# Rescheduling the tail of the second attention and the start of the expert stage: PE, DVE and ACT order, the waits that guard the shared transpose bank, and the place of the block-list scratch

A Trainium2 kernel in raw Bass, reviewed for correctness before it was run.

## The reference

~~~python
import numpy as np
import jax
import jax.numpy as jnp
def _softmax(x, axis=-1):
    return jax.nn.softmax(x, axis=axis)
def _gelu(x):
    return jax.nn.gelu(x, approximate=True)
def _silu(x):
    return jax.nn.silu(x)
def _sigmoid(x):
    return jax.nn.sigmoid(x)
def _layernorm(x, axis=-1, eps=1e-05):
    m = jnp.mean(x, axis=axis, keepdims=True)
    v = jnp.var(x, axis=axis, keepdims=True)
    return (x - m) / jnp.sqrt(v + eps)
def _scatter_add(tgt, idx, src, axis=0):
    return tgt.at[idx].add(src)
def _segment_sum(src, seg, n):
    return jax.ops.segment_sum(src, seg, n)
kernel_name = 'mk_perceiver_d1_seqx_r2_88ca54'
def setup_inputs(seed: int=0):
    np.random.seed(seed)
    _w = jnp.asarray
    def _rec_inputs():
        import jax
        import jax.numpy as jnp
        _rk = jax.random.key(seed)
        x = -0.0003929 + 0.9999 * jax.random.normal(jax.random.fold_in(_rk, 1), (8, 64, 512), jnp.float32)
        _lenS = 64 - jax.random.randint(jax.random.fold_in(_rk, 7), (8,), 0, max(1, 64 // 4) + 1, jnp.int32)
        _lenS2 = 512 - jax.random.randint(jax.random.fold_in(_rk, 8), (8,), 0, max(1, 512 // 4) + 1, jnp.int32)
        _ctx_1024P = jax.random.normal(jax.random.fold_in(_rk, 11), (8, 16, 512), jnp.float32)
        _ctx_1024c = jax.random.dirichlet(jax.random.fold_in(_rk, 511), 0.3 * jnp.ones((16,), jnp.float32), (8, 512))
        _ctx_1024t = jnp.einsum('bsk,bkd->bsd', _ctx_1024c, _ctx_1024P)
        _ctx_1024t = _ctx_1024t * jax.lax.rsqrt(jnp.mean(jnp.square(_ctx_1024t)) + 1e-12) * 0.953939
        ctx_1024 = -1.39393e-06 + 0.999914 * (_ctx_1024t + 0.3 * jax.random.normal(jax.random.fold_in(_rk, 611), (8, 512, 512), jnp.float32))
        return (x, ctx_1024)
    x, ctx_1024 = _rec_inputs()
    def _L0_xattn_setup():
        import jax, jax.numpy as jnp
        import numpy as np
        B, C_LEN, Q_LEN, D = (8, 1024, 256, 512)
        key = jax.random.key(seed)
        ks = jax.random.split(key, 10)
        scale = 1.0 / np.sqrt(D)
        return {'c': jax.random.normal(ks[0], (B, C_LEN, D), dtype=jnp.float32), 'q': jax.random.normal(ks[1], (B, Q_LEN, D), dtype=jnp.float32), 'w_cq': jax.random.normal(ks[2], (D,), dtype=jnp.float32) * scale, 'b_cq': jax.random.normal(ks[3], (), dtype=jnp.float32) * scale, 'w_c': jax.random.normal(ks[4], (D,), dtype=jnp.float32) * scale, 'b_c': jax.random.normal(ks[5], (), dtype=jnp.float32) * scale, 'w_q': jax.random.normal(ks[6], (D,), dtype=jnp.float32) * scale, 'b_q': jax.random.normal(ks[7], (), dtype=jnp.float32) * scale, 'W_l': jax.random.normal(ks[8], (D, 4 * D), dtype=jnp.float32) * (1.0 / np.sqrt(4 * D)), 'b_l': jax.random.normal(ks[9], (D,), dtype=jnp.float32) * (1.0 / np.sqrt(4 * D))}
    _L0_xattn_all = _L0_xattn_setup()
    _L0_xattn_in = {k: v for k, v in _L0_xattn_all.items() if k in ('w_cq', 'b_cq', 'w_c', 'b_c', 'w_q', 'b_q', 'W_l', 'b_l')}
    del _L0_xattn_all
    def _L0_attn_setup():
        import jax, jax.numpy as jnp
        import numpy as np
        import math
        D_MODEL = 512
        NUM_HEADS = 16
        HEAD_DIM = D_MODEL // NUM_HEADS
        B, S = (2, 1024)
        def _causal_attn(q, k, v):
            scale = 1.0 / math.sqrt(q.shape[-1])
            scores = jnp.einsum('bthd,bshd->bhts', q, k) * scale
            t = q.shape[1]
            mask = jnp.tril(jnp.ones((t, t), dtype=bool))
            scores = jnp.where(mask, scores, -jnp.inf)
            attn = jax.nn.softmax(scores, axis=-1)
            return jnp.einsum('bhts,bshd->bthd', attn, v)
        key = jax.random.key(seed)
        ks = jax.random.split(key, 7)
        sc = 0.02
        return {'x': jax.random.normal(ks[0], (B, S, D_MODEL), dtype=jnp.float32), 'Wqkv_w': jax.random.normal(ks[1], (3 * D_MODEL, D_MODEL), dtype=jnp.float32) * sc, 'Wqkv_b': jnp.zeros((3 * D_MODEL,), dtype=jnp.float32), 'conv_w': jax.random.normal(ks[2], (D_MODEL, D_MODEL, 3), dtype=jnp.float32) * sc, 'conv_b': jnp.zeros((D_MODEL,), dtype=jnp.float32), 'out_w': jax.random.normal(ks[3], (D_MODEL, D_MODEL), dtype=jnp.float32) * sc, 'out_b': jnp.zeros((D_MODEL,), dtype=jnp.float32)}
    _L0_attn_all = _L0_attn_setup()
    _L0_attn_in = {k: v for k, v in _L0_attn_all.items() if k in ('Wqkv_w', 'Wqkv_b', 'conv_w', 'conv_b', 'out_w', 'out_b')}
    del _L0_attn_all
    def _L0_ffn_setup():
        import jax, jax.numpy as jnp
        import numpy as np
        B, S, D, E, F = (2, 512, 512, 14, 1024)
        key = jax.random.key(seed)
        k0, k1, k2, k3 = jax.random.split(key, 4)
        h = jax.random.normal(k0, (B, S, D), jnp.float32)
        gate_w = jax.random.normal(k1, (E, D), jnp.float32) * 0.02
        w1 = jax.random.normal(k2, (E, D, F), jnp.float32) * (1.0 / np.sqrt(D).astype(np.float32))
        b1 = jnp.zeros((E, F), jnp.float32)
        w2 = jax.random.normal(k3, (E, F, D), jnp.float32) * (1.0 / np.sqrt(F).astype(np.float32))
        b2 = jnp.zeros((E, D), jnp.float32)
        return {'h': h, 'gate_w': gate_w, 'w1': w1, 'b1': b1, 'w2': w2, 'b2': b2}
    _L0_ffn_all = _L0_ffn_setup()
    _L0_ffn_in = {k: v for k, v in _L0_ffn_all.items() if k in ('gate_w', 'w1', 'b1', 'w2', 'b2')}
    del _L0_ffn_all
    return {'x': x, 'ctx_1024': ctx_1024, 'L0_xattn_w_cq': _L0_xattn_in['w_cq'], 'L0_xattn_b_cq': _L0_xattn_in['b_cq'], 'L0_xattn_w_c': _L0_xattn_in['w_c'], 'L0_xattn_b_c': _L0_xattn_in['b_c'], 'L0_xattn_w_q': _L0_xattn_in['w_q'], 'L0_xattn_b_q': _L0_xattn_in['b_q'], 'L0_xattn_W_l': _L0_xattn_in['W_l'], 'L0_xattn_b_l': _L0_xattn_in['b_l'], 'L0_attn_Wqkv_w': _L0_attn_in['Wqkv_w'], 'L0_attn_Wqkv_b': _L0_attn_in['Wqkv_b'], 'L0_attn_conv_w': _L0_attn_in['conv_w'], 'L0_attn_conv_b': _L0_attn_in['conv_b'], 'L0_attn_out_w': _L0_attn_in['out_w'], 'L0_attn_out_b': _L0_attn_in['out_b'], 'L0_ffn_gate_w': _L0_ffn_in['gate_w'], 'L0_ffn_w1': _L0_ffn_in['w1'], 'L0_ffn_b1': _L0_ffn_in['b1'], 'L0_ffn_w2': _L0_ffn_in['w2'], 'L0_ffn_b2': _L0_ffn_in['b2']}
def reference(x, ctx_1024, L0_xattn_w_cq, L0_xattn_b_cq, L0_xattn_w_c, L0_xattn_b_c, L0_xattn_w_q, L0_xattn_b_q, L0_xattn_W_l, L0_xattn_b_l, L0_attn_Wqkv_w, L0_attn_Wqkv_b, L0_attn_conv_w, L0_attn_conv_b, L0_attn_out_w, L0_attn_out_b, L0_ffn_gate_w, L0_ffn_w1, L0_ffn_b1, L0_ffn_w2, L0_ffn_b2):
    import jax
    import jax.numpy as jnp
    def _L0_xattn_ref(c, q, w_cq, b_cq, w_c, b_c, w_q, b_q, W_l, b_l):
        import jax, jax.numpy as jnp
        import numpy as np
        B, C_LEN, Q_LEN, D = (8, 1024, 256, 512)
        cq = jnp.einsum('bcd,bqd,d->bcq', c, q, w_cq) + b_cq
        s = (c @ w_c + b_c)[:, :, None] + (q @ w_q + b_q)[:, None, :] + cq
        a = jax.nn.softmax(s, axis=2)
        c2q_att = jnp.einsum('bcq,bqd->bcd', a, q)
        b_att = jax.nn.softmax(jnp.max(s, axis=2), axis=1)
        q2c_att = jnp.einsum('bc,bcd->bd', b_att, c)[:, None, :]
        x = jnp.concatenate([c, c2q_att, c * c2q_att, c * q2c_att], axis=-1)
        z = x @ W_l.T + b_l
        return z
    def _L0_attn_ref(x, Wqkv_w, Wqkv_b, conv_w, conv_b, out_w, out_b):
        import jax, jax.numpy as jnp
        import numpy as np
        import math
        D_MODEL = 512
        NUM_HEADS = 16
        HEAD_DIM = D_MODEL // NUM_HEADS
        B, S = (2, 1024)
        def _causal_attn(q, k, v):
            scale = 1.0 / math.sqrt(q.shape[-1])
            scores = jnp.einsum('bthd,bshd->bhts', q, k) * scale
            t = q.shape[1]
            mask = jnp.tril(jnp.ones((t, t), dtype=bool))
            scores = jnp.where(mask, scores, -jnp.inf)
            attn = jax.nn.softmax(scores, axis=-1)
            return jnp.einsum('bhts,bshd->bthd', attn, v)
        b, s, d = x.shape
        qkv = x @ Wqkv_w.T + Wqkv_b
        qkv = qkv.reshape(b, s, 3, NUM_HEADS, HEAD_DIM)
        q, k, v = (qkv[:, :, 0], qkv[:, :, 1], qkv[:, :, 2])
        ctx = _causal_attn(q, k, v)
        ctx_c = ctx.reshape(b, s, d).transpose(0, 2, 1)
        conv_out = jax.lax.conv_general_dilated(ctx_c, conv_w, window_strides=(1,), padding=[(1, 1)], dimension_numbers=('NCH', 'OIH', 'NCH')) + conv_b[None, :, None]
        q2 = conv_out.transpose(0, 2, 1).reshape(b, s, NUM_HEADS, HEAD_DIM)
        ctx2 = _causal_attn(q2, k, v)
        out = ctx2.reshape(b, s, d) @ out_w.T + out_b
        return out
    def _L0_ffn_ref(h, gate_w, w1, b1, w2, b2):
        import jax, jax.numpy as jnp
        import numpy as np
        B, S, D, E, F = (2, 512, 512, 14, 1024)
        Bb, Ss, Dd = h.shape
        x = h.reshape(Bb * Ss, Dd)
        logits = x @ gate_w.T
        probs = jax.nn.softmax(logits, axis=-1)
        top2_p, top2_i = jax.lax.top_k(probs, 2)
        w = top2_p / jnp.maximum(top2_p.sum(-1, keepdims=True), 1e-10)
        hh = jnp.einsum('nd,edf->nef', x, w1) + b1
        hh = jax.nn.gelu(hh, approximate=False)
        all_out = jnp.einsum('nef,efd->ned', hh, w2) + b2
        n = jnp.arange(x.shape[0])
        out0 = all_out[n, top2_i[:, 0]]
        out1 = all_out[n, top2_i[:, 1]]
        moe_out = w[:, 0:1] * out0 + w[:, 1:2] * out1
        result = jnp.clip(x + moe_out, -100.0, 100.0).reshape(Bb, Ss, Dd)
        return result
    x = x + _L0_xattn_ref(_layernorm(x, axis=-1), ctx_1024, L0_xattn_w_cq, L0_xattn_b_cq, L0_xattn_w_c, L0_xattn_b_c, L0_xattn_w_q, L0_xattn_b_q, L0_xattn_W_l, L0_xattn_b_l)
    x = x + _L0_attn_ref(_layernorm(x, axis=-1), L0_attn_Wqkv_w, L0_attn_Wqkv_b, L0_attn_conv_w, L0_attn_conv_b, L0_attn_out_w, L0_attn_out_b)
    x = x + _L0_ffn_ref(_layernorm(x, axis=-1), L0_ffn_gate_w, L0_ffn_w1, L0_ffn_b1, L0_ffn_w2, L0_ffn_b2)
    return x
_drawn_inputs = setup_inputs
def setup_inputs(seed=0):
    import zlib
    import numpy as np
    out = dict(_drawn_inputs(seed))
    spreads = {'L0_attn_Wqkv_b': (0.0, 0.1),
     'L0_attn_conv_b': (0.0, 2.0),
     'L0_attn_out_b': (0.0, 0.1),
     'L0_ffn_b1': (0.0, 0.372),
     'L0_ffn_b2': (0.0, 0.1)}
    factors = {'L0_attn_conv_w': 6.044}
    for name, (base, spread) in spreads.items():
        noise = np.random.default_rng([zlib.crc32(name.encode()), seed]).standard_normal(out[name].shape)
        drawn = base * np.exp(spread * noise) if base else spread * noise
        out[name] = jnp.asarray(drawn.astype(out[name].dtype))
    for name, factor in factors.items():
        out[name] = (out[name] * factor).astype(out[name].dtype)
    return out
~~~

## The kernel before

This version passed the check below.

Parts that the change does not touch are left out, as marked.

~~~python
from contextlib import ExitStack
import concourse.bass as bass
from concourse import mybir
F32 = mybir.dt.float32
F32R = mybir.dt.float32r
I32 = mybir.dt.int32
U32 = mybir.dt.uint32
BF16 = mybir.dt.bfloat16
ALU = mybir.AluOpType
ACT = mybir.ActivationFunctionType
AX = mybir.AxisListType
P = 128
B, S = 8, 64
D = 512
Q = 512
KT = D // P
N = B * S
NT = N // P
H, DH = 16, 32
HR = P // DH
E, F = 14, 1024
FT = F // P
MAX_BLOCKS = E + (2 * N - 1) // P + 1
OVER = MAX_BLOCKS - E
MORE = N // P - 1
ROW_BLOCKS = E + E * MORE + 1
EPS = 1e-5
MASKED = -1e30
CLIP = 100.0
CONSTS = 9
ROWS3 = 64 + E
SCORE_PARAMS = 4
PARAMS = 8
Q2C = 300
SCALE = float(DH) ** -0.5
def perceiver_kernel(nc, t, out):
    ctx = ExitStack()
    with ctx:
        def sb(name, shape, dt=F32):
            return ctx.enter_context(nc.sbuf_tensor(name, shape, dt))
        def overlaid(name, rounded_name, shape):
            with nc.sbuf_tensor(name, shape, F32) as plain:
                pass
            return plain, sb(rounded_name, shape, F32R)
        def sem(name):
            return ctx.enter_context(nc.semaphore(name))
        rows_dram = nc.dram_tensor("rows_dram", [ROW_BLOCKS * P, D], F32).ap()
# ... lines 48 to 50 left out
        before = sb("before", [P, P])
        expert_row_i = sb("expert_row_i", [P, E], I32); over_row_i = sb("over_row_i", [P, OVER], I32)
        causal = sb("causal", [P, S])
        eps = sb("eps", [P, 1])
        ident_bf = sb("ident_bf", [P, P], BF16); zero_bf = sb("zero_bf", [P, P], BF16)
        causal_bf = sb("causal_bf", [P, 8, S], BF16)
        expert_row = sb("expert_row", [P, E])
        over_row = sb("over_row", [P, OVER])
        slot_row = before
        wcq = sb("wcq", [P, KT]); wq = sb("wq", [P, KT]); wc = sb("wc", [P, KT])
# ... lines 61 to 70 left out
        w1, w1_lo = overlaid("w1", "w1_lo", [P, 2, KT * F])
        w2, w2_lo = overlaid("w2", "w2_lo", [P, 2, FT * D])
        wl = w2[:, :, :].rearrange("p a (k n) -> p (a k) n", n=D)
        w1_tiles = w1[:, :, :].rearrange("p a (k n) -> p (a k) n", n=D)
# ... lines 75 to 94 left out
        last_w, last_wT = (c_flat[:, at:at + 1024].rearrange("p (i t s) -> p i t s", i=2, t=NT) for at in (0, 1024))
        A2, A2r = overlaid("A2", "A2r", [P, 3 * KT * N + KT * B * (S + 2)])
        zero_rows = A2[:, 7680:8192]
        cwT = A2[:, 0:2048].rearrange("p (k n) -> p k n", k=KT)
        c2qT, ccT, cqT = (A2[:, at:at + D].rearrange("p (k n) -> p k n", k=KT) for at in (2048, 2560, 3072))
        parts = A2r[:, 3584:7680].rearrange("p (q a n) -> p q a n", q=4, a=2).rearrange(
            "p q a (k n) -> p q a k n", k=KT)
# ... lines 102 to 106 left out
        PAIR = KT * B // 2 * (S + 2)
# ... lines 108 to 110 left out
        CONV_ORDER = (2, 0, 1)
        conv_hi = (q_hi, k_hi, cn_hi)
        conv_lo = w1_lo[:, :, :].rearrange("p a (k n) -> p (a k) n", n=D)[:, KT:4 * KT, :]
        sco = w2[:, 1, 2048:4096].rearrange("p (u r k) -> p u r k", u=2, k=S)
        prb = A2[:, 2048:4096].rearrange("p (u r k) -> p u r k", u=2, k=S)
        prT = A2[:, 4096:6144].rearrange("p (u c n) -> p u c n", u=2, n=P)
        xg = A2[:, 0:1024].rearrange("p (u d) -> p u d", u=2)
        hpre = A2[:, 2048:3072]
        hT = A2[:, 3072:5120].rearrange("p (u f n) -> p u f n", u=2, f=FT)
        ysb = A2[:, 5120:6144].rearrange("p (u d) -> p u d", u=2)
        att_f, att_r = overlaid("att_f", "att_r", [P, 2 * Q])
        att = att_f[:, 0:Q]
        attT = att_f[:, Q:2 * Q].rearrange("p (k n) -> p k n", k=KT); c2q = sb("c2q", [P, D])
        slot_row_i = c2q[:, 0:P].bitcast(I32)
        over_e, over_r = (c2q[:, at:at + E * MORE] for at in (2 * P, 2 * P + P // 2))
        over_e_i, over_r_i = over_e.bitcast(I32), over_r.bitcast(I32)
        st = sb("st", [P, NT, 6]); mv = sb("mv", [P, NT, 2])
# ... lines 128 to 139 left out
        sel = sb("sel", [P, NT, E], BF16); sel_before = sb("sel_before", [P, NT, E], BF16)
        offset = sb("offset", [P, E]); beyond = sb("beyond", [P, E]); level = sb("level", [P, MORE])
        more = sb("more", [P, E, MORE]); made = sb("made", [P, E, MORE]); far = sb("far", [P, E])
        slot = sb("slot", [P, E])
        slot_c = sb("slot_c", [P, 2, E]); key = sb("key", [P, E, MORE]); base_slot = sb("base_slot", [P, 2])
        slot_k = sb("slot_k", [P, 2, NT]); slot_i = sb("slot_i", [P, 2, NT], I32)
        rank = sb("rank", [P, 2]); rel, inb, ww = (sb(v, [P, 2, 2, NT]) for v in ("rel", "inb", "ww")); lpos = sb("lpos", [P, 2, NT]); lw = sb("lw", [P, 2, NT]); wgot = sb("wgot", [P, 2, NT])
        G = 3 * FT // 4
        CH = G // 2
        c_hi_all = c_hi[:, :, :].rearrange("p k n -> p (k n)")
        w2_hi = [[A2r[:, 6144:7168], A2r[:, 7168:8192], wqkv_lo_flat[:, 4096:5120]],
                 [c_hi_all[:, 0:1024], c_hi_all[:, 1024:2048], wqkv_lo_flat[:, 5120:6144]]]
        h_hi = [v[:, 0:G * P].rearrange("p (f n) -> p f n", f=G) for v in (A2r[:, 1024:2048], att_r[:, :])]
        h_lo = A2r[:, 3072:5120].rearrange("p (u f n) -> p u f n", u=2, f=FT)[:, :, 0:G, :]
        c_hi_flat = c_hi[:, :, :].rearrange("p k n -> p (k n)")
        c_raw_flat = c_raw[:, :, :].rearrange("p k n -> p (k n)")
        ahead = [[wqkv_lo_flat[:, 0:F], wqkv_lo_flat[:, F:2 * F], A2r[:, 0:F], A2r[:, F:2 * F]],
                 [c_hi_flat[:, 0:F], c_hi_flat[:, F:2 * F],
                  w1_lo[:, 1, 2 * F:3 * F], w1_lo[:, 1, 3 * F:4 * F]]]
        ahead_raw = [[wqkv_flat[:, 0:F], wqkv_flat[:, F:2 * F], A2[:, 0:F], A2[:, F:2 * F]],
                     [c_raw_flat[:, 0:F], c_raw_flat[:, F:2 * F],
                      w1[:, 1, 2 * F:3 * F], w1[:, 1, 3 * F:4 * F]]]
        ahead_hi = [[wqkv_lo_flat[:, (2 + k) * F:(3 + k) * F] for k in range(KT)],
                    [w1_lo[:, 0, 0:F], w1_lo[:, 0, F:2 * F], w1_hi[:, 1, 2 * F:3 * F], w1_hi[:, 1, 3 * F:4 * F]]]
        wsel3 = att_f[:, 0:NT * ROWS3].rearrange("p (t e) -> p t e", t=NT)
        spread_rows = (attT[:, :, :], att[:, :].rearrange("p (t n) -> p t n", t=NT))
        slots_c = A2[:, 4096:4096 + 2 * (NT - 1) * E].rearrange("p (c t e) -> p c t e", c=2, t=NT - 1)
        bm, bv = (A2[:, at:at + OVER * E * MORE].rearrange("p (o i) -> p o i", o=OVER) for at in (4096, 4608))
        cnt = c2q[:, 3 * P:3 * P + NT * 2 * E].rearrange("p (t e) -> p t e", t=NT)
        blk_f = sb("blk_f", [P, 2, MAX_BLOCKS]); blk_i = sb("blk_i", [P, 2, MAX_BLOCKS], I32)
        steps = sb("steps", [P, 4])
        np_f = sb("np_f", [P, 4]); np_s = sb("np_s", [P, 2]); pairs_i = sb("pairs_i", [P, 2], I32)
        b1_sb = sb("b1_sb", [P, 2, FT])
        banks = ctx.enter_context(nc.psum_tensor("banks", [P, 8, 512], F32))
        pb = [banks[:, i, :] for i in range(8)]
        Z = pb[0:4]
        SC, TR, CQ, MI = pb[4:8]
        FB, PT, TB, PS, PO = pb[0:2], pb[2:4], pb[4], banks[:, 5:7, :], pb[7]
        LG = pb[6][:, 0:E]
        CNT = pb[5]
        HALF = (pb[4][:, 0:D // 2], pb[5][:, 0:D // 2])
        HP, HT, XT, YP = (pb[0:2], pb[2:4]), pb[4:6], pb[6], pb[7]
        XF = pb[2:4]
        x_in = [sem(f"x_in{n}") for n in range(NT)]
        qkv_high, qk_low, c_low = map(sem, ("qkv_high", "qk_low", "c_low"))
        wl_high, wl_low = sem("wl_high"), sem("wl_low")
        part_high = [sem(f"part_high{q}") for q in range(4)]; part_low = [sem(f"part_low{q}") for q in range(4)]
        conv_high, conv_low, pool_low, o_low = map(sem, ("conv_high", "conv_low", "pool_low", "o_low"))
        part_taken = sem("part_taken")
# ... lines 189 to 197 left out
        normed, var_ready, root_ready = sem("normed"), sem("var_ready"), sem("root_ready")
        cT_psum, cT_ready, cw_ready = sem("cT_psum"), sem("cT_ready"), sem("cw_ready")
        s_psum, nmax_ready, exp_done, r_psum = map(sem, ("s_psum", "nmax_ready", "exp_done", "r_psum"))
        aT_psum, aT_ready, cq_psum, c2q_ready = map(sem, ("aT_psum", "aT_ready", "cq_psum", "c2q_ready"))
# ... lines 202 to 209 left out
        hrec_ready, pr_ready, pT_psum, pT_ready = map(sem, ("hrec_ready", "pr_ready", "pT_psum", "pT_ready"))
        o_psum, o_ready, out_psum, out_taken = map(sem, ("o_psum", "o_ready", "out_psum", "out_taken"))
        lg_psum, lg_taken, lexp_done = map(sem, ("lg_psum", "lg_taken", "lexp_done"))
        top_ready = sem("top_ready")
# ... lines 214 to 241 left out
        BEFORE = [("qk", 0, f) for f in range(0, 2 * KT, 2)]
        FILLS = BEFORE + [("v", 0), ("qk", 1, 0), ("qk", 1, 2), ("qk", 1, 4), ("qk", 1, 6),
# ... lines 244 to 250 left out
        def pieces(part, n):
            return parts_ahead[:, n - 1] if part == 0 and n else parts[:, part]
        def source(part, n):
            return (cT[:, :, tile(n)], c2qT, ccT, cqT)[part]
# ... lines 255 to 261 left out
        WL_ORDER = (0, 3, 1, 2)
# ... lines 263 to 270 left out
        def _(sp):
# ... lines 272 to 314 left out
            sp.dma_start(wqkv_flat[:, 0:2 * F].rearrange("p (k f) -> p k f", k=2), first[0][:, 0:2]).then_inc(ahead_in[0], 16)
            sp.dma_start(A2[:, 0:2 * F].rearrange("p (k f) -> p k f", k=2), first[0][:, 2:4]).then_inc(ahead_in[1], 16)
            sp.dma_start(c_raw_flat.rearrange("p (k f) -> p k f", k=2), first[1][:, 0:2]).then_inc(ahead_in[2], 16)
            sp.wait_ge(filled, len(FILLS))
# ... lines 319 to 378 left out
        def _(act):
# ... lines 380 to 387 left out
            def copy_cT(l, n):
                act.wait_ge(cT_psum, NT * l + n + 1)
                nc.scalar.activation((c_hi if l == 1 else cT)[:, :, tile(n)], turn_bank(l, n)[:, :].rearrange(
                    "p (k n) -> p k n", k=KT), ACT.Copy).then_inc(cT_ready, 1)
            def widen_first():
                act.wait_ge(widths_in, 32)
                act.wait_ge(cT_ready, 1)
                for k in range(KT):
                    nc.scalar.activation(cwT[:, k, tile(0)], cT[:, k, tile(0)], ACT.Identity, bias=wq[:, k:k + 1],
# ... lines 397 to 400 left out
            def high_part(part, n):
                if part == 0:
                    act.wait_ge(cT_ready, n + 1)
                elif part == 1:
                    act.wait_ge(c2qT_ready, n + 1)
# ... lines 406 to 594 left out
            for n in range(NT):
                exp_logits(n)
            def gelu(b, u, loaded, first=False):
                act.wait_ge(hT_psum, b + 1)
                for f in range(FT):
                    if f == 0:
                        act.wait_ge(b1_in[u], loaded)
                    ins = nc.scalar.activation(hT[:, u, f, :], HT[f // 4][:, tile(f % 4)], ACT.Gelu,
                                               bias=b1_sb[:, u, f:f + 1])
                    if f == G - 1 and not first:
                        ins.then_inc(gelu_half, 1)
                ins.then_inc(gelu_done, 1)
# ... lines 607 to 610 left out
                act.wait_ge(w2_in[u], loaded)
                for i in range(CH):
                    at = slice(2 * i * D, 2 * (i + 1) * D)
                    nc.scalar.activation(w2_hi[u][i], w2[:, u, at], ACT.Copy).then_inc(w2_high, 1)
            def store_first(b, u):
                act.wait_ge(y_taken, b + 2)
                act.dma_start(rows_dram[b * P:(b + 1) * P, :], ysb[:, u, :]).then_inc(y_free[u], 16)
            def store_y(b, u, turn=None):
                row = rows_of(act, b)
                if turn is not None:
                    act.wait_ge(y_psum, b + 3)
                    act.wait_ge(y_free[u], 16 * turn)
                    nc.scalar.activation(ysb[:, u, :], YP[:, :], ACT.Copy).then_inc(y_taken, 1)
                act.wait_ge(y_taken, b + 2)
                act.dma_start(rows_dram.rearrange("(b p) d -> b p d", p=P)[bass.ds(row, 1)]
                              .rearrange("o p d -> p (o d)"), ysb[:, u, :]).then_inc(y_free[u], 16)
            split_hi(0, next_in[0], 16, range(2, KT))
            gelu(0, 0, 16, True)
            split_hi(0, w1_in[0], 16, range(2))
            split_hi(1, next_in[1], 16, range(2))
            act.wait_ge(scattered, 16 * 2 * NT)
            store_first(0, 0)
            gelu(1, 1, 16, True)
            for count, n in ((gelu_half, 2), (h_high, 2), (w2_high, 2 * CH)):
                act.sem_inc(count, n)
            split_hi(1, w1_in[1], 16, range(2, KT))
            store_first(1, 1)
            high_w2(2, 0, 32)
            gelu(2, 0, 32)
            pairs = pair_count(act)
            with act.Fori(2, pairs) as i:
                for u in range(2):
                    split_hi(u, w1_in[u], 16 * i, range(KT))
                    if u == 0:
                        high_w2(2 * i - 1, 1, 16 * i)
                    else:
                        high_w2(2 * i, 0, 16 * i + 16)
                    store_y(2 * i - 2 + u, u, i)
                    if u == 0:
                        gelu(2 * i - 1, 1, 16 * i)
                    else:
                        gelu(2 * i, 0, 16 * i + 16)
            last = act.value_load(pairs_i[0:1, 1:2], min_val=E // 2 - 1, max_val=MAX_BLOCKS // 2 - 1)
            gelu(2 * last + 1, 1, 16 * last + 16, True)
            act.wait_ge(y_free[1], 16 * last + 16)
            for c in range(2):
# ... lines 657 to 663 left out
        def _(pool):
# ... lines 665 to 683 left out
            pool.wait_ge(consts, CONSTS - 1)
            nc.gpsimd.iota(over_row_i[:, :], pattern=[[1, OVER]], base=1, channel_multiplier=0).then_inc(consts, 1)
            nc.gpsimd.memset(zero_rows, 0.0).then_inc(zero_made, 1)
            nc.gpsimd.memset(b2_r[:, :].bitcast(F32), 0.0).then_inc(zero_made, 1)
# ... lines 688 to 711 left out
            nc.gpsimd.iota(slot_row_i, pattern=[[1, P]], base=1, channel_multiplier=0).then_inc(slot_row_made, 1)
            nc.gpsimd.iota(over_e_i, pattern=[[1, E], [0, MORE]], base=0, channel_multiplier=0).then_inc(slot_row_made, 1)
            nc.gpsimd.iota(over_r_i, pattern=[[-1, E * MORE]], base=E * MORE, channel_multiplier=0).then_inc(slot_row_made, 1)
            for side in (0, S + 1):
                nc.gpsimd.memset(o_lo[0][:, :, :, side:side + 1].bitcast(F32), 0.0).then_inc(pads_ready, 1)
# ... lines 717 to 751 left out
        def _(dve):
# ... lines 753 to 800 left out
            def widen(n):
                dve.wait_ge(cT_ready, n + 1)
                for k in range(KT):
                    nc.vector.tensor_scalar(cwT[:, k, tile(n)], cT[:, k, tile(n)], wcq[:, k:k + 1], wq[:, k:k + 1],
# ... lines 805 to 870 left out
            def low_c(n):
                dve.wait_ge(cT_ready, NT + n + 1)
                nc.vector.tensor_tensor(c_lo[:, :, tile(n)], turn_bank(1, n)[:, :].rearrange("p (k n) -> p k n", k=KT),
                                        c_hi[:, :, tile(n)].bitcast(F32), ALU.subtract).then_inc(c_low, 1)
# ... lines 875 to 976 left out
            def take_out(m):
                n = m % NT
                dve.wait_ge(o_psum, 2 * m + 2)
                for w in range(2):
# ... lines 981 to 984 left out
                    else:
                        dst = cT[:, w:KT:2, tile(n)].rearrange("p h (b s) -> p h b s", b=2)
                    nc.vector.tensor_tensor(dst, src, bias, ALU.add).then_inc(o_ready, 1)
                if m >= NT:
                    return
                for w in range(2):
                    dve.wait_ge(o_ready, 2 * m + w + 1)
                    for hp in range(2):
                        k, b = w + 2 * hp, 2 * (n % 2)
# ... lines 994 to 1039 left out
            def spread(n):
# ... lines 1041 to 1045 left out
                dve.wait_ge(spread_ready, 2 * n + 2)
            def place(n):
                pos = cnt[:, n, 0:E]
                link(nc.vector.scalar_tensor_tensor(far[:, :], pos, float(P), beyond[:, :], ALU.is_ge, ALU.mult))
# ... lines 1050 to 1069 left out
            def list_blocks():
# ... lines 1071 to 1082 left out
                link(nc.vector.tensor_tensor(flat[2], flat[0], flat[1], ALU.mult))
                link(nc.vector.tensor_tensor(bm, over_row[:, :].unsqueeze(2).to_broadcast([P, OVER, E * MORE]),
                                             flat[2].unsqueeze(1).to_broadcast([P, OVER, E * MORE]), ALU.is_equal))
                for i in range(2):
                    link(nc.vector.tensor_tensor(bv, bm, flat[3 + i].unsqueeze(1).to_broadcast([P, OVER, E * MORE]),
                                                 ALU.mult))
                    link(nc.vector.tensor_reduce(blk_f[:, i, E:MAX_BLOCKS], bv, AX.X, ALU.add))
                link(nc.vector.tensor_scalar(blk_f[:, 1, E:MAX_BLOCKS], blk_f[:, 1, E:MAX_BLOCKS], -1.0,
                                             float(ROW_BLOCKS - 1), ALU.mult, ALU.add))
# ... lines 1092 to 1131 left out
            def take_xT(b, u):
                dve.wait_ge(xT_psum, b + 1)
                if not isinstance(b, int) or b >= 2:
                    dve.wait_ge(h_psum, b - 1)
                turned = (XF[b] if isinstance(b, int) and b < 2 else XT)[:, :].rearrange("p (k n) -> p k n", k=KT)
                nc.vector.tensor_copy(xr[:, 0, u], turned).then_inc(xT_hi, 1)
                dve.wait_ge(xT_hi, b + 1)
# ... lines 1139 to 1175 left out
            finish(0)
            take_out(5)
            norm(0)
            softmax(7)
            finish(1)
            take_out(6)
            sums(7)
            take_logits(0)
            variance(1)
            choose(0)
            after_choice(0)
            norm_by_root(1)
            finish(2)
            take_counts(0)
            variance(2)
            spread(0)
            take_out(7)
            take_logits(1)
            choose(1)
            norm_by_root(2)
            after_choice(1)
            finish(3)
            variance(3)
            take_counts(1)
            norm_by_root(3)
            place(0)
            take_logits(2)
            choose(2)
            after_choice(2)
            spread(1)
            take_counts(2)
            spread(2)
            take_logits(3)
            choose(3)
            take_counts(3)
            spread(3)
            take_xT(0, 0)
            after_choice(3)
            place_rest()
            take_xT(1, 1)
            split_lo_ahead(1, range(1))
            split_lo_ahead(1, range(1, KT))
            def take_h(b, u):
                dve.wait_ge(h_psum, b + 1)
                if not isinstance(b, int) or b:
                    dve.wait_ge(hT_psum, b)
                for c in range(2):
# ... lines 1223 to 1302 left out
            def close(n):
                y = got[:, n, 0, :]
                dve.wait_ge(last_psum, n + 1)
                link(nc.vector.tensor_tensor(y, pb[n][:, :], cn[:, n, :], ALU.add))
                nc.vector.tensor_scalar(y, y, CLIP, -CLIP, ALU.min, ALU.max).then_inc(clipped, 1)
            for n in range(NT):
                add_gathered(n, 0)
# ... lines 1310 to 1317 left out
        def _(pe):
# ... lines 1319 to 1368 left out
            def attend(n):
# ... lines 1370 to 1373 left out
                else:
                    pe.wait_ge(cT_ready, 2)
                for k in range(KT):
                    for j in range(2):
# ... lines 1378 to 1428 left out
            def fill_conv(slot, g, bank, parts):
# ... lines 1430 to 1432 left out
                if 0 in parts:
                    pe.wait_ge(o_ready, 4 * n + 4)
                    pe.wait_ge(pads_ready, 4 + 2 * n)
                    if n == 0 and f == 0:
                        pe.wait_ge(conv_high, 6)
                    for i, (tap, k) in enumerate(taps):
                        mm(onto, conv_hi[tap][:, k, tile(f)], o_hi[:, k, 4 * n:4 * n + 4, tap:tap + S],
                           start=(i == 0), stop=False)
                    if n == 0 and f == 0:
                        pe.wait_ge(conv_low, 6)
                    for tap, k in taps:
# ... lines 1444 to 1451 left out
            def fill(*slot, parts=(0, 1)):
                what, n = slot[0:2]
                g = piece(*slot)
                bank = FB[g % 2]
                if g >= 2 and 0 in parts:
                    pe.wait_ge(fill_taken, g - 1)
                if what == "conv":
                    fill_conv(slot, g, bank, parts)
                    return
                if what == "qk":
                    pe.wait_ge(cT_ready, NT + 2 * n + 2)
                    pe.wait_ge(qk_low, slot[2] // 2 + 1)
                    tokens = slice(2 * P * n, 2 * P * (n + 1))
# ... lines 1465 to 1486 left out
            def scores(m, half):
                n = m % NT
                if half == 0:
# ... lines 1490 to 1496 left out
                    for b in range(2):
                        mm(PS[:, b, :], ident_bf[:, :], causal_bf[:, :, :].rearrange("p h k -> p (h k)"),
                           start=True, stop=False, skip_group_check=True)
                else:
                    pe.wait_ge(half_scored, m + 1)
                for c in range(KT):
                    for b in range(2):
                        r = 2 * half + b
                        for j in range(2):
                            rows = slice(DH * r, DH * (r + 1))
                            cols = slice(n * P + S * j, n * P + S * (j + 1))
                            at = 2 * P * half + S * c
                            ins = mm(PS[S * j:S * (j + 1), b, at:at + S], qT[rows, c, cols],
                                     kT[rows, c, cols], start=False, stop=True, skip_group_check=True)
                ins.then_inc(sc_psum if half else half_scored, 1)
            def values(m):
                pe.wait_ge(pr_ready, m + 1)
                if m:
                    pe.wait_ge(pT_ready, 2 * m)
                for g in range(2 * HR):
                    ins = nc.tensor.transpose(PT[g // 4][:, tile(g % 4)],
                                              prb[:, m % 2, 2 * g:2 * g + 2, :].rearrange("p h k -> p (h k)"),
                                              ident[:, :])
                ins.then_inc(pT_psum, 1)
            def outputs(m):
                n, u = m % NT, m % 2
                pe.wait_ge(pT_ready, 2 * m + 2)
                if m >= 2 * NT - 2:
                    pe.wait_ge(cT_ready, m + 3)
                if m:
                    pe.wait_ge(o_ready, 2 * m)
                    pe.wait_ge(o_low, 4 * min(m, NT))
                if m < NT:
                    pe.wait_ge(vx_in[n], 32)
                for hp in range(2):
                    for j in range(2):
                        for r in range(HR):
                            for w in range(2):
                                h = HR * (2 * hp + w) + r
                                v = vN if w == j else vX
                                at = 2 * P * w + P * hp + S * j
                                ins = mm(out_bank(w)[DH * r:DH * (r + 1), at:at + S],
                                         v[S * w:S * (w + 1), n, DH * h:DH * (h + 1)],
                                         prT[S * w:S * (w + 1), u, 4 * (r % 2) + 2 * (r // 2) + hp, S * j:S * (j + 1)],
                                         start=True, stop=True)
                ins.then_inc(o_psum, 2)
            def out_project(n, half):
                g = len(FILLS) + n
                if half == 0:
                    if n >= 2:
                        pe.wait_ge(out_taken, n - 1)
                    else:
                        pe.wait_ge(fill_taken, g - 1)
                    pe.wait_ge(o_ready, 2 * (NT + n) + 2)
                    if n == 0:
                        pe.wait_ge(wo_in, 16)
                for k in range(half * KT // 2, (half + 1) * KT // 2):
                    ins = mm(FB[g % 2][:, :], cT[:, k, tile(n)], wo[:, k, :], start=(k == 0), stop=(k == KT - 1))
                if half:
                    ins.then_inc(out_psum, 1)
            def turn_gate(n):
                pe.wait_ge(normed, 2 * NT + n + 1)
                if n:
                    pe.wait_ge(cT_ready, 2 * NT + n)
                pe.wait_ge(o_ready, 2 * (NT + min(n + 2, NT)))
                transposes(TB, cn[:, n, :]).then_inc(cT_psum, 1)
            def gate_logits(n):
                pe.wait_ge(cT_ready, 2 * NT + n + 1)
                pe.wait_ge(sub_ready, 2 * NT)
                if n:
                    pe.wait_ge(lg_taken, n)
                for k in range(KT):
                    ins = mm(LG, cT[:, k, tile(n)], gate[:, k, :], start=(k == 0), stop=(k == KT - 1))
                ins.then_inc(lg_psum, 1)
            def counts(n):
                pe.wait_ge(sel_ready, n + 1)
                pe.wait_ge(sub_ready, 2 * NT)
                if n:
                    pe.wait_ge(before_ready, n)
                    pe.wait_ge(count_taken, n)
                for i, own in enumerate((before_bf, ones_bf)):
                    at = i * E
                    if n:
                        mm(CNT[:, at:at + E], ones_bf[:, :], sel_before[:, n, :], start=True, stop=False)
                    ins = mm(CNT[:, at:at + E], own[:, :], sel[:, n, :], start=(n == 0), stop=True)
                ins.then_inc(count_psum, 1)
            fill(*BEFORE[0])
# ... lines 1584 to 1619 left out
            def dispatch(n, e):
                pe.wait_ge(spread_ready, 2 * n + e + 1)
                if n == 0 and e == 0:
                    pe.wait_ge(pT_ready, 4 * NT)
                    for i in range(2):
                        mm(XF[i][:, :], zero_bf[:, :], causal_bf[:, :, :].rearrange("p h k -> p (h k)"),
                           start=True, stop=False, skip_group_check=True)
                for k in range(KT):
                    ins = mm(XF[e][:, tile(k)], cn[:, n, tile(k)], spread_rows[e][:, n, :],
                             start=False, stop=(n == NT - 1), skip_group_check=True)
                if n == NT - 1:
                    ins.then_inc(xT_psum, 1)
# ... lines 1632 to 1638 left out
            scores(5, 1)
            values(4)
            fill("conv", 1, 3)
            outputs(4)
            scores(6, 0)
            scores(6, 1)
            values(5)
            out_project(0, 0)
            out_project(0, 1)
            outputs(5)
            scores(7, 0)
            out_project(1, 0)
            scores(7, 1)
            values(6)
            turn_gate(0)
            out_project(1, 1)
            outputs(6)
            gate_logits(0)
            out_project(2, 0)
            out_project(2, 1)
            values(7)
            turn_gate(1)
            counts(0)
            outputs(7)
            gate_logits(1)
            out_project(3, 0)
            out_project(3, 1)
            turn_gate(2)
            counts(1)
            dispatch(0, 0)
            gate_logits(2)
            turn_gate(3)
            dispatch(0, 1)
            counts(2)
            gate_logits(3)
            dispatch(1, 0)
            dispatch(1, 1)
            counts(3)
            dispatch(2, 0)
            dispatch(3, 0)
            dispatch(2, 1)
            dispatch(3, 1)
            def turn_x(b, u, loaded):
                pe.wait_ge(xg_in[u], loaded)
                pe.wait_ge(xT_ready, b)
                transposes(XT, xg[:, u, :]).then_inc(xT_psum, 1)
            def hidden(b, u, order=range(KT), done=0):
                pe.wait_ge(xT_ready, b + 1)
                if not isinstance(b, int) or b >= 2:
                    pe.wait_ge(hpre_ready, 2 * b - 2)
                first = isinstance(b, int) and b < 2
                for i, k in enumerate(order):
                    i += done
                    pe.wait_ge(lo_ready, KT * b + i + 1)
                    part = slice(k * F, (k + 1) * F)
                    high = ahead_hi[b][k] if first else w1_hi[:, u, part]
# ... lines 1695 to 1697 left out
                        mm(HP[u][c][:, :], xr[:, 0, u, k, :], high[:, at], start=(i == 0), stop=False)
                        mm(HP[u][c][:, :], xr[:, 0, u, k, :], low[:, at], start=False, stop=False)
                        ins = mm(HP[u][c][:, :], xr[:, 1, u, k, :], high[:, at], start=False,
                                 stop=(i == KT - 1))
                if done + len(order) == KT:
                    ins.then_inc(h_psum, 1)
                return ins
            def turn_hidden(b):
                pe.wait_ge(hpre_ready, 2 * b + 2)
                if not isinstance(b, int) or b:
                    pe.wait_ge(gelu_done, b)
                for f in range(FT):
                    ins = nc.tensor.transpose(HT[f // 4][:, tile(f % 4)], hpre[:, tile(f)], ident[:, :])
                ins.then_inc(hT_psum, 1)
            def output(b, u, loaded, between=None):
                pe.wait_ge(gelu_done, b + 1)
                pe.wait_ge(w2_in[u], loaded)
                if not isinstance(b, int) or b:
                    pe.wait_ge(y_taken, b + 1)
                if isinstance(b, int):
                    for f in range(FT):
                        if between and f == FT // 2:
                            between()
                        ins = mm(YP[:, :], hT[:, u, f, :], w2[:, u, f * D:(f + 1) * D],
                                 start=(f == 0), stop=(f == FT - 1))
                else:
                    ins = split_output(YP[:, :], b, u, 0, D, between)
                ins.then_inc(y_psum, 1)
            def split_output(onto, b, u, at, width, between=None):
                for f in range(G, FT):
                    mm(onto, hT[:, u, f, :], w2[:, u, f * D + at:f * D + at + width], start=(f == G), stop=False)
                if between:
                    between()
                pe.wait_ge(h_low, b + 1)
                for f in range(G):
                    if f % 2 == 0:
                        pe.wait_ge(w2_low, CH * b + f // 2 + 1)
                    cols = slice(f * D + at, f * D + at + width)
                    own = slice(f % 2 * D + at, f % 2 * D + at + width)
                    mm(onto, h_hi[u][:, f, :], w2_hi[u][f // 2][:, own], start=False, stop=False)
                    mm(onto, h_hi[u][:, f, :], w2_lo[:, u, cols], start=False, stop=False)
                    ins = mm(onto, h_lo[:, u, f, :], w2_hi[u][f // 2][:, own], start=False, stop=(f == G - 1))
                return ins
# ... lines 1741 to 1790 left out
            for n in range(NT):
                mm(pb[n][:, :], wselT[:, n, :], b2_r[:, :], start=True, stop=False, skip_group_check=True)
            pe.wait_ge(gelu_done, 2 * last + 2)
            pe.wait_ge(w2_in[1], 16 * last + 16)
            for c in range(2):
                for f in range(FT):
                    at = f * D + c * D // 2
                    ins = mm(HALF[c], hT[:, 1, f, :], w2[:, 1, at:at + D // 2], start=(f == 0), stop=(f == FT - 1))
                ins.then_inc(half_psum, 1)
                if c == 0:
# ... lines 1801 to 1803 left out
            for n in range(NT):
                mm(pb[n][:, :], last_wT[:, 0, n, :], ysb[:, 0, :], start=False, stop=False, skip_group_check=True)
                for c in range(2):
                    if n == 0:
                        pe.wait_ge(half_taken, 2 + c)
                    half = slice(c * D // 2, (c + 1) * D // 2)
                    ins = mm(pb[n][:, half], last_wT[:, 1, n, :], ysb[:, 1, half], start=False, stop=True,
                             skip_group_check=True)
                ins.then_inc(last_psum, 1)
_NAMES = ["x", "ctx", "ctxT", "wcqT", "wqT", "wcT", "b_cq", "b_c", "b_q", "wlT", "b_l", "wqkvT", "qkv_bT", "convT",
          "conv_bT", "woT", "out_b", "gateT", "w1", "b1T", "w2", "b2"]
def kernel(x, ctx_1024, L0_xattn_w_cq, L0_xattn_b_cq, L0_xattn_w_c, L0_xattn_b_c, L0_xattn_w_q, L0_xattn_b_q,
# ... lines 1816 to 1822 left out
    laid = {
# ... lines 1824 to 1834 left out
        "gateT": np.asarray(L0_ffn_gate_w).T,
        "w1": L0_ffn_w1, "b1T": np.asarray(L0_ffn_b1).reshape(E, FT, P).transpose(0, 2, 1),
        "w2": L0_ffn_w2, "b2": L0_ffn_b2,
    }
    nc = bacc.Bacc("TRN2", target_bir_lowering=False, num_devices=1)
    arrays, t = {}, {}
    for name in _NAMES:
        a = np.ascontiguousarray(laid[name])
        arrays["in_" + name] = a
        t[name] = nc.dram_tensor("in_" + name, a.shape, mybir.dt.from_np(a.dtype), kind="ExternalInput").ap()
    out = nc.dram_tensor("out", [N, D], F32, kind="ExternalOutput").ap()
# ... lines 1846 to 1849 left out
~~~

## The change

The change shortens the stretch between the last attention outputs and the first expert blocks. PE computes `counts(0)` and `outputs(7)` before the second gate transpose, starts `out_project(3, 0)` while that transpose is copied, and issues `gate_logits(3)` before `counts(2)`; the waits that share `TB` are rewritten for the new order. ACT runs the second block's GELU before it waits to store the first block's result, so the block-list scratch `bm`/`bv` moves out of the bytes that GELU writes. DVE places the first token tile earlier, and the first blocks' interleaved work moves to just before the last output matmul.

~~~diff
--- before.py
+++ after.py
@@ -163,9 +163,9 @@
                     [w1_lo[:, 0, 0:F], w1_lo[:, 0, F:2 * F], w1_hi[:, 1, 2 * F:3 * F], w1_hi[:, 1, 3 * F:4 * F]]]
         wsel3 = att_f[:, 0:NT * ROWS3].rearrange("p (t e) -> p t e", t=NT)
         spread_rows = (attT[:, :, :], att[:, :].rearrange("p (t n) -> p t n", t=NT))
         slots_c = A2[:, 4096:4096 + 2 * (NT - 1) * E].rearrange("p (c t e) -> p c t e", c=2, t=NT - 1)
-        bm, bv = (A2[:, at:at + OVER * E * MORE].rearrange("p (o i) -> p o i", o=OVER) for at in (4096, 4608))
+        bm, bv = (A2[:, at:at + OVER * E * MORE].rearrange("p (o i) -> p o i", o=OVER) for at in (6144, 6656))
         cnt = c2q[:, 3 * P:3 * P + NT * 2 * E].rearrange("p (t e) -> p t e", t=NT)
         blk_f = sb("blk_f", [P, 2, MAX_BLOCKS]); blk_i = sb("blk_i", [P, 2, MAX_BLOCKS], I32)
         steps = sb("steps", [P, 4])
         np_f = sb("np_f", [P, 4]); np_s = sb("np_s", [P, 2]); pairs_i = sb("pairs_i", [P, 2], I32)
@@ -628,10 +628,10 @@
             gelu(0, 0, 16, True)
             split_hi(0, w1_in[0], 16, range(2))
             split_hi(1, next_in[1], 16, range(2))
             act.wait_ge(scattered, 16 * 2 * NT)
+            gelu(1, 1, 16, True)
             store_first(0, 0)
-            gelu(1, 1, 16, True)
             for count, n in ((gelu_half, 2), (h_high, 2), (w2_high, 2 * CH)):
                 act.sem_inc(count, n)
             split_hi(1, w1_in[1], 16, range(2, KT))
             store_first(1, 1)
@@ -1193,13 +1193,13 @@
             take_logits(1)
             choose(1)
             norm_by_root(2)
             after_choice(1)
+            place(0)
             finish(3)
             variance(3)
             take_counts(1)
             norm_by_root(3)
-            place(0)
             take_logits(2)
             choose(2)
             after_choice(2)
             spread(1)
@@ -1521,9 +1521,9 @@
             def outputs(m):
                 n, u = m % NT, m % 2
                 pe.wait_ge(pT_ready, 2 * m + 2)
                 if m >= 2 * NT - 2:
-                    pe.wait_ge(cT_ready, m + 3)
+                    pe.wait_ge(cT_ready, 2 * NT + 1)
                 if m:
                     pe.wait_ge(o_ready, 2 * m)
                     pe.wait_ge(o_low, 4 * min(m, NT))
                 if m < NT:
@@ -1557,9 +1557,9 @@
             def turn_gate(n):
                 pe.wait_ge(normed, 2 * NT + n + 1)
                 if n:
                     pe.wait_ge(cT_ready, 2 * NT + n)
-                pe.wait_ge(o_ready, 2 * (NT + min(n + 2, NT)))
+                pe.wait_ge(o_ready, 2 * (NT + min(2 * n + 2, NT)))
                 transposes(TB, cn[:, n, :]).then_inc(cT_psum, 1)
             def gate_logits(n):
                 pe.wait_ge(cT_ready, 2 * NT + n + 1)
                 pe.wait_ge(sub_ready, 2 * NT)
@@ -1656,22 +1656,22 @@
             gate_logits(0)
             out_project(2, 0)
             out_project(2, 1)
             values(7)
-            turn_gate(1)
             counts(0)
             outputs(7)
+            turn_gate(1)
+            out_project(3, 0)
             gate_logits(1)
-            out_project(3, 0)
             out_project(3, 1)
             turn_gate(2)
             counts(1)
             dispatch(0, 0)
             gate_logits(2)
             turn_gate(3)
             dispatch(0, 1)
+            gate_logits(3)
             counts(2)
-            gate_logits(3)
             dispatch(1, 0)
             dispatch(1, 1)
             counts(3)
             dispatch(2, 0)
@@ -1715,9 +1715,9 @@
                 if not isinstance(b, int) or b:
                     pe.wait_ge(y_taken, b + 1)
                 if isinstance(b, int):
                     for f in range(FT):
-                        if between and f == FT // 2:
+                        if between and f == FT - 1:
                             between()
                         ins = mm(YP[:, :], hT[:, u, f, :], w2[:, u, f * D:(f + 1) * D],
                                  start=(f == 0), stop=(f == FT - 1))
                 else:
~~~

## The check

The check is the build for the chip, then a run in the instruction-level simulator with its race detector on. The run must end, and the outputs must be finite and agree with the reference within bounds. The ways it can end:

A. it passes
B. a data race: two accesses to the same memory (SBUF, PSUM or DRAM) that nothing orders, a PSUM bank conflict among them
C. a semaphore race: a wait that different increments can meet, or an increment or clear that is not ordered with a wait and can change what the wait sees
D. deadlock or hang: instructions wait on each other for ever, whether the build finds the cycle, the simulator stops, or the run times out
E. NaN or inf turns up in an output or on the way
F. wrong values: finite, but they differ from the reference by more than the check allows
G. a read of memory that was never written or still holds another tile's data, or an access out of bounds
H. the build refuses the kernel: no space, an operand or instruction that the hardware rules do not allow, or a check of the builder such as low-precision accumulation
I. the chip stops the program with an error

## The review, before the run

**Transpose bank `TB` (`pb[4]`).** The paired waits indicate that `outputs` and `turn_gate` share it. The new PE order is `turn_gate(0)`, `outputs(6)`, `outputs(7)`, `turn_gate(1)`, `turn_gate(2)`, `turn_gate(3)`.
- `turn_gate(0)` waits for `o_ready` 2*(4+2) = 12, so outputs 0 to 5 are taken.
- `outputs(6)` waits for `cT_ready` 9, as before.
- `outputs(7)` now waits for 9 instead of 10. `pe.wait_ge(o_ready, 2 * m)` gives 14, so output 6 has left the bank.
- `turn_gate(1)` waits for 2*(4+min(4,4)) = 16, so output 7 is taken.
- `turn_gate(2)` and `turn_gate(3)` wait for 16 and for the previous copy (`cT_ready` 10 and 11).

Every change of owner is covered. The Trainium skill's PSUM page makes any two engines on one bank and quadrant a collision, so these waits had to change with the order.

**`cT` tiles.** The copy after `turn_gate(n)` overwrites tile n, which `out_project(n)` reads. `out_project(1, 1)` still precedes `turn_gate(1)`, and `out_project(3, 1)` precedes `turn_gate(3)`. `out_project(3, 0)` waits for `o_ready` 2*(4+3)+2 = 16 and `out_taken` 2.

**Interleaved accumulation.** `gate_logits(1)` now sits between the halves of `out_project(3)`. It writes `LG` in `pb[6]`, while the open group is in `FB`, `pb[0:2]`. The zero region is per bank, so the partial sum survives.

**Deadlock, PE against DVE.**
- `counts(0)` needs `choose(0)`, which DVE reaches after `take_logits(0)`; `gate_logits(0)` is earlier on PE.
- `take_counts(0)` then releases DVE towards `take_out(7)`, fed by `outputs(7)`.
- `turn_gate(1)` needs `norm_by_root(1)` and `take_out(7)`, neither of which needs a later PE step.
- `finish(3)` needs `out_project(3, 1)`, whose predecessor `gate_logits(1)` needs the tile 1 copy and `lg_taken` 1.
- `gate_logits(3)` needs `lg_taken` 3 and `cT_ready` 12; `take_logits(2)` precedes `take_counts(2)` on DVE. No cycle.

**Deadlock, ACT.** The ACT order of the probability-transpose copies against `copy_cT(2, 1)` is not shown. If `copy_cT(2, 1)` came before the copy for m = 7, `outputs(7)` would wait for `pT_ready` 16, held behind a transpose issued after it. The old PE order issued `values(7)` before `turn_gate(1)`, and DVE runs `sums(7)` well before `norm_by_root(1)`, so the harmless order is far more natural. This place deserves the least trust.

**`gelu(1, 1, 16, True)` before `store_first(0, 0)`.** It needs `hT_psum` 2. If the hidden call interleaves `turn_hidden(1)` in `output(0)`, that arrives before `y_psum`, so no new cycle forms. It writes `hT` u=1, `A2[4096:5120]`, without first waiting for `y_taken` 2. `bm` and `bv` were at 4096 and 4608 and would have been exposed. They are 8*42 = 336 wide and now cover 6144–6479 and 6656–6991. `slots_c` remains at 4096; the `scattered` wait still stands before this GELU.

**New home of `bm`/`bv`.**
- A2's size suggests the padded conv operand starts at 6144. PE read it in fills before `outputs(4)`, and DVE has since waited on later PE increments.
- The next visible writer is `high_w2(2, 0, 32)` into `A2r[:, 6144:7168]`. In ACT order it follows every wait that protected the old location, plus `store_first(1, 1)` with `y_taken` 3.
- `zero_rows` (7680 on) and `ysb` (5120–6143) are disjoint.

**`place(0)`.** It reads `cnt[:, 0, 0:E]`, taken earlier and already used by `spread(0)`. It still follows `choose(1)`, `after_choice(1)` and `take_out(7)`. It passes only `finish(3)`, `variance(3)`, `take_counts(1)` and `norm_by_root(3)`, and its first step is linked. The hidden body is a small risk.

**`between` at `FT - 1`.** With FT = 8 it is still called once, before the last matmul and `y_psum`. `HT` is `pb[4:6]` and `YP` is `pb[7]`. The dynamic blocks use `split_output`, which is unchanged.

**Semaphore counts, shapes and numerics.** The number of increments is unchanged, and no operand shape, dtype or formula changes.

Chances: A 0.83, B 0.05, C 0.01, D 0.07, E 0.01, F 0.01, G 0.01, H 0.005, I 0.005.

Forecast: A

## The result

The version passed the check. It also gave the right result on a Trainium2 chip.

## An earlier try

An earlier version of this change failed with a data race:

~~~text
RaceCondition: Single-core race (core 0)
WRITE(A2) without proper synchronization with prior op WRITE(A2) which is Activation instruction #163, but this WRITE is only synchronized with Activation instructions through #160.
Prior Instruction I-645 : ACT Activation wait:S[b1_in1]>=16 out=[dt.float32@A2_set+4096:[[8256, 128], [1, 128]]] in=[dt.float32@banks_set+2048:[[4096, 128], [1, 128]], dt.float32@b1_sb_set+8:[[16, 128], [1, 1]], 1, 0] func=ActivationFunctionType.Gelu 
Current Instruction I-1877 : DVE TensorTensor wait:S[dve_step]>=212 out=[dt.float32@A2_set+4096:[[8256, 128], [1, 336]]] in=[dt.float32@over_row_set:[[8, 128], [1, 8], [0, 42]], dt.float32@key_set:[[42, 128], [0, 8], [1, 42]]] op=AluOpType.is_equal  update:S[dve_step]++1
~~~

From that version to this one:

~~~diff
--- before.py
+++ after.py
@@ -158,19 +158,19 @@
                   w1_lo[:, 1, 2 * F:3 * F], w1_lo[:, 1, 3 * F:4 * F]]]
         ahead_raw = [[wqkv_flat[:, 0:F], wqkv_flat[:, F:2 * F], A2[:, 0:F], A2[:, F:2 * F]],
                      [c_raw_flat[:, 0:F], c_raw_flat[:, F:2 * F],
                       w1[:, 1, 2 * F:3 * F], w1[:, 1, 3 * F:4 * F]]]
         ahead_hi = [[wqkv_lo_flat[:, (2 + k) * F:(3 + k) * F] for k in range(KT)],
                     [w1_lo[:, 0, 0:F], w1_lo[:, 0, F:2 * F], w1_hi[:, 1, 2 * F:3 * F], w1_hi[:, 1, 3 * F:4 * F]]]
         wsel3 = att_f[:, 0:NT * ROWS3].rearrange("p (t e) -> p t e", t=NT)
         spread_rows = (attT[:, :, :], att[:, :].rearrange("p (t n) -> p t n", t=NT))
         slots_c = A2[:, 4096:4096 + 2 * (NT - 1) * E].rearrange("p (c t e) -> p c t e", c=2, t=NT - 1)
-        bm, bv = (A2[:, at:at + OVER * E * MORE].rearrange("p (o i) -> p o i", o=OVER) for at in (4096, 4608))
+        bm, bv = (A2[:, at:at + OVER * E * MORE].rearrange("p (o i) -> p o i", o=OVER) for at in (6144, 6656))
         cnt = c2q[:, 3 * P:3 * P + NT * 2 * E].rearrange("p (t e) -> p t e", t=NT)
         blk_f = sb("blk_f", [P, 2, MAX_BLOCKS]); blk_i = sb("blk_i", [P, 2, MAX_BLOCKS], I32)
         steps = sb("steps", [P, 4])
         np_f = sb("np_f", [P, 4]); np_s = sb("np_s", [P, 2]); pairs_i = sb("pairs_i", [P, 2], I32)
         b1_sb = sb("b1_sb", [P, 2, FT])
         banks = ctx.enter_context(nc.psum_tensor("banks", [P, 8, 512], F32))
         pb = [banks[:, i, :] for i in range(8)]
         Z = pb[0:4]
         SC, TR, CQ, MI = pb[4:8]
~~~

## Which parts matter

Each of these was run through the same check:

- the change without its part at lines 167 to 167 (from `bm, bv = (A2[:, at:at + OVER * E * MORE].rearrange("p (o i) -> p o i",`) of the kernel before: failed with a data race ("RaceCondition: Single-core race (core 0) / WRITE(A2) without proper synchronization with prior op WRITE(A2) which is Activation instruction #163, but this WRITE is only synchronized with Activation instructions through #160. / Prior Instruction I-645 : ACT Activation wait:S[b1_in1]>=16 out=[dt.float32@A2_set+4096:[[8256, 128], [1, 128]]] in=[dt.float32@banks_set+2048:[[4096, 128], [1, 128]], dt.float32@b1_sb_set+8:[[16, 128], [1, 1]], 1, 0] func=ActivationFunctionType.Gelu ")
- the change without its part at lines 632 to 1197 (from `store_first(0, 0)`) of the kernel before: read memory that it had not written, or went out of bounds ("RuntimeError: Attempt to read data for sbuf tensor slot_i (id: 95) accessed memory that's uninitialized")
- the change without its part at lines 1525 to 1561 (from `pe.wait_ge(cT_ready, m + 3)`) of the kernel before: deadlocked ("DeadlockException: Deadlock detected! / simulate(): machine quiescent with 23 timeline(s) still parked — deadlock: /   core 0 I-108: parked on SemWait { wait: SyncWait { sync_type: semaphore, id: 192, ant_name: Some("out_psum"), wait_mode: sem_ge_imm, wait_value: Some(4), wait_reg: None }, receive_overhead_ns: 0 }")

## Why

**Scratch under the GELU output.** `hT` starts at `A2` column 3072 and each half `u` is 8*128 = 1024 wide, so `hT[:, 1]` starts at 4096. The old `bm` also started at 4096 and is 8*42 = 336 wide.

In the kernel before, ACT ran `store_first(0, 0)` first, whose `act.wait_ge(y_taken, b + 2)` is a wait for 2, and only then `gelu(1, 1, 16, True)`. The two failing runs indicate that this step carried the order between DVE's mask and the GELU; no run isolates the ACT order alone. With the GELU in front and the old addresses, both the earlier try and the run without line 167 report a race on `A2`.

The report's operands identify the writer. `A2_set+4096`, `banks_set+2048` (2048/512 = bank 4, which is `HT[0]`) and `b1_sb_set+8` (u = 1, f = 0) are the first activation of `gelu(1, 1, 16, True)`. The other write is the `is_equal` of 336 columns into `bm`.

At 6144 and 6656 the scratch covers 6144–6479 and 6656–6991, clear of `hT` (3072–5119) and of `ysb` (5120–6143). The next visible writer there is `high_w2(2, 0, 32)` through `A2r[:, 6144:7168]`. On ACT it still comes after `store_first(0, 0)` and its wait for `y_taken` 2. `slots_c` stays at 4096, and `act.wait_ge(scattered, 16 * 2 * NT)` still precedes the GELU. The race detector accepted both places.

**Transpose bank `TB`.** The code's waits pair `outputs` and `turn_gate` on this bank. Each round of four copies adds 4 to `cT_ready`, so the copy after `turn_gate(0)` brings it to 9 and the copy after `turn_gate(1)` to 10. PE now runs `outputs(7)` first and `turn_gate(1)` after it.

With the old `pe.wait_ge(cT_ready, m + 3)`, the waiter `outputs(7)` wants 10, and the holder `turn_gate(1)` comes later on the same engine. The run without lines 1525 to 1561 deadlocked. Its printed waiter wants `out_psum` 4, which is given by `out_project(3, 1)`, also behind `outputs(7)` on PE. The engine of that waiter is not printed.

The new `2 * NT + 1` is 9, and it is met before `outputs(7)`. The other half of the pair, `min(2 * n + 2, NT)`, makes `turn_gate(1)` wait for `o_ready` 16. The old value is 2*(4+3) = 14, which can leave output 7 uncollected when the transpose writes the bank. Dropping this half alone was not run.

**`place(0)`.** It moves up on DVE, still behind `take_out(7)` and `after_choice(1)`. The run without lines 632 to 1197 read `slot_i` uninitialised. That range ends at the inserted call, while the deletion of the old call lies a few lines further on. The likely reading is that this run had no `place(0)` at all. On that reading it shows that the call is needed; it does not test the new position or the ACT order.

**Not settled.** No run isolates the move of `between` to `FT - 1`, the swap of `gate_logits(3)` with `counts(2)`, or the split of `out_project(3)` around `gate_logits(1)`. The passing run shows only that they hold together. Most of the body of `place` and the producer of `y_taken` for the first blocks are left out, so the exact increment that orders `list_blocks` before later ACT writes is inferred.

## On a chip

The version also gave the right result on a Trainium2 chip, as the result states. The Trainium skill's PSUM page says that a collision of two engines on one bank and quadrant raises an error and is not arbitrated; nothing shown covers repeated chip runs or other inputs.

## The review in hindsight

The forecast of A was right. Two steps decided it, and the runs agree with both, though the wait for 16 was not tested alone.

The first is that the early GELU writes `A2[4096:5120]` "without first waiting for `y_taken` 2", so that `bm` and `bv` "would have been exposed". The earlier try failed with that race, between the GELU and the write of `bm`. The review then followed the new columns to their next writer and found it behind the same waits.

The second is the count on `TB`: 12, 9, 14 and 16 for the successive owners. The review said that "these waits had to change with the order", but gave bank collision as the reason, which fits the `turn_gate` wait. The run with both old waits deadlocked, which fits the `outputs` wait. The step that was available and not taken was to try the old `m + 3` in the new order: 10 for `outputs(7)`, supplied by `turn_gate(1)` behind it on PE.

The place named as deserving the least trust, the ACT order of the probability copies against `copy_cT(2, 1)`, depended on lines not shown. The passing run closes it.

## What to carry to other kernels

When an instruction moves in front of a wait, look for every buffer that the wait protected for it, including scratch overlaid on the bytes it writes. Here a wait written for a store also ordered a mask against a GELU. When two users of one PSUM bank swap places on an engine, recompute the waits on both sides with numbers: a threshold that only a later step of the same engine can meet is a deadlock.
